# A change to a kernel

A Trainium2 kernel in raw Bass. Each change is traced through the code before it is run; then its result is given, and at the end why.

## The inputs

From the reference program:

~~~python
kernel_name = 'mk_prb_d1_jaxref_r8_934f95'
_drawn_inputs = setup_inputs
def setup_inputs(seed: int=0):
    np.random.seed(seed)
    _w = jnp.asarray
    def _L0_attn_setup():
        import jax, jax.numpy as jnp
        import numpy as np
        D_MODEL, H, DK, DV = (128, 16, 64, 64)
        key = jax.random.key(seed)
        ks = jax.random.split(key, 9)
        s = lambda fan_in: 1.0 / np.sqrt(fan_in)
        return {'x': jax.random.normal(ks[0], (2, 256, D_MODEL), dtype=jnp.float32), 'Wq': jax.random.uniform(ks[1], (D_MODEL, H * DK), jnp.float32, -s(D_MODEL), s(D_MODEL)), 'bq': jax.random.uniform(ks[2], (H * DK,), jnp.float32, -s(D_MODEL), s(D_MODEL)), 'Wk': jax.random.uniform(ks[3], (D_MODEL, DK), jnp.float32, -s(D_MODEL), s(D_MODEL)), 'bk': jax.random.uniform(ks[4], (DK,), jnp.float32, -s(D_MODEL), s(D_MODEL)), 'Wv': jax.random.uniform(ks[5], (D_MODEL, DV), jnp.float32, -s(D_MODEL), s(D_MODEL)), 'bv': jax.random.uniform(ks[6], (DV,), jnp.float32, -s(D_MODEL), s(D_MODEL)), 'Wo': jax.random.uniform(ks[7], (H * DV, D_MODEL), jnp.float32, -s(H * DV), s(H * DV)), 'bo': jax.random.uniform(ks[8], (D_MODEL,), jnp.float32, -s(H * DV), s(H * DV))}
    _L0_attn_in = _L0_attn_setup()
    def _L0_ffn_setup():
        import jax, jax.numpy as jnp
        import numpy as np
        TOP_K = 2
        EPS = 1e-10
        key = jax.random.key(seed)
        k1, k2, k3, k4 = jax.random.split(key, 4)
        B, S, H, E = (4, 256, 128, 8)
        tokens = jax.random.normal(k1, (B, S, H), dtype=jnp.float32)
        router_w = jax.random.normal(k2, (E, H), dtype=jnp.float32) * (1.0 / np.sqrt(H))
        router_b = jax.random.normal(k3, (E,), dtype=jnp.float32) * 0.01
        expert_weights = jax.random.normal(k4, (E, H, H), dtype=jnp.float32) * (1.0 / np.sqrt(H))
        return {'tokens': tokens, 'router_w': router_w, 'router_b': router_b, 'expert_weights': expert_weights}
    _L0_ffn_in = _L0_ffn_setup()
    _d = {'L0_attn_x': _L0_attn_in['x'], 'L0_attn_Wq': _L0_attn_in['Wq'], 'L0_attn_bq': _L0_attn_in['bq'], 'L0_attn_Wk': _L0_attn_in['Wk'], 'L0_attn_bk': _L0_attn_in['bk'], 'L0_attn_Wv': _L0_attn_in['Wv'], 'L0_attn_bv': _L0_attn_in['bv'], 'L0_attn_Wo': _L0_attn_in['Wo'], 'L0_attn_bo': _L0_attn_in['bo'], 'L0_ffn_router_w': _L0_ffn_in['router_w'], 'L0_ffn_router_b': _L0_ffn_in['router_b'], 'L0_ffn_expert_weights': _L0_ffn_in['expert_weights']}
    _x0 = _d['L0_attn_x']
    _d['L0_attn_x'] = jax.random.normal(jax.random.fold_in(jax.random.key(seed), 1), (8, 512, 128), dtype=_x0.dtype)
    del _x0
    return _d
def setup_inputs(seed=0):
    import zlib
    import numpy as np
    out = dict(_drawn_inputs(seed))
    spreads = {}
    factors = {'L0_attn_Wq': 6.265,
     'L0_attn_bq': 8.0,
     'L0_attn_Wk': 6.35,
     'L0_attn_bk': 64.0,
     'L0_attn_Wv': 3.809,
     'L0_attn_bo': 3.744,
     'L0_attn_bv': 2.719}
    for name, (base, spread) in spreads.items():
        noise = np.random.default_rng([zlib.crc32(name.encode()), seed]).standard_normal(out[name].shape)
        drawn = base * np.exp(spread * noise) if base else spread * noise
        out[name] = jnp.asarray(drawn.astype(out[name].dtype))
    for name, factor in factors.items():
        out[name] = (out[name] * factor).astype(out[name].dtype)
    return out
~~~

## The kernel

This version passes the check below. Parts that the changes do not touch are left out, as marked.

~~~python
from contextlib import ExitStack
import concourse.bass as bass
from concourse import mybir
F32 = mybir.dt.float32
F32R = mybir.dt.float32r
F16 = mybir.dt.float16
I32 = mybir.dt.int32
ALU = mybir.AluOpType
ACT = mybir.ActivationFunctionType
AX = mybir.AxisListType
P = 128
B, S, D = 8, 512, 128
H, DK = 16, 64
EXPERTS = 8
T = S // P
PAIRS = H // 2
UNITS = B * H
HALF = EXPERTS // 2
VW = 2 * DK + 1
VS = VW + 1
LN_EPS = 1e-5
MOE_EPS = 1e-10
RSQRT_MAGIC = 0x5F3759DF
NEWTON = 4
EXP_TOP = 8.0
LN_EXP_TOP = 2.0794415416798357
VALUE_TOP = 1024.0
SCALE = float(DK) ** -0.5
LN_STEPS = 2 + 1 + 2 + 3 * NEWTON
GATE_STEPS = 29
# ... lines 31 to 33 left out
WQ0 = RT0 + EXPERTS
WE0 = WQ0 + H * DK
WCOLS = WE0 + EXPERTS * D
# ... lines 37 to 39 left out
CCOLS = RANK0 + EXPERTS
def live(b, h, ahead):
    return not isinstance(b, int) or 0 <= H * b + h + ahead < UNITS
def build(nc, x, weights, wo, columns, out):
    ctx = ExitStack()
    with ctx:
        def sb(name, shape, dt):
            return ctx.enter_context(nc.sbuf_tensor(name, shape, dt))
        def ps(name, shape, dt=F32):
            return ctx.enter_context(nc.psum_tensor(name, shape, dt))
        def sem(name):
            return ctx.enter_context(nc.semaphore(name))
# ... lines 52 to 83 left out
        q_lo = sb("q_lo", [P, 2, S], F32R)
# ... lines 85 to 91 left out
        recip = sb("recip", [P, 2, T], F32)
# ... lines 93 to 106 left out
        work_ps = ps("work_ps", [P, S])
        side_ps = ps("side_ps", [P, S])
# ... lines 109 to 120 left out
        router_up, logits_set, shifted_set, exp_logits_set, gate_step = (
            sem("router_up"), sem("logits_set"), sem("shifted_set"), sem("exp_logits_set"), sem("gate_step"))
        gates_set = sem("gates_set")
        experts_up, experts_step = sem("experts_up"), sem("experts_step")
        q_up, q_hi_set, q_lo_set = sem("q_up"), sem("q_hi_set"), sem("q_lo_set")
        q_full_in = [sem("q_full_in0"), sem("q_full_in1")]
        max_up, max_set = sem("max_up"), sem("max_set")
        shift_up, shift_row_set = sem("shift_up"), sem("shift_row_set")
        shift_in = [sem("shift_in0"), sem("shift_in1")]
        scores_up, exp_set, e_lo_set = sem("scores_up"), sem("exp_set"), sem("e_lo_set")
        pv_up, recip_set, o_parts_set, o_pair_set = sem("pv_up"), sem("recip_set"), sem("o_parts_set"), sem("o_pair_set")
        ot_up, ot_set = sem("ot_up"), sem("ot_set")
        wo_up, attn_set, final_up, final_set = sem("wo_up"), sem("attn_set"), sem("final_up"), sem("final_set")
        stored = sem("stored")
        def over_batches(eng, body):
            body(0)
            with eng.Fori(1, B - 1) as b:
                body(b)
            body(B - 1)
        block = ctx.enter_context(nc.Block())
        @block.sync
        def _(sp):
# ... lines 143 to 147 left out
            for i in range(1, B):
                sp.dma_start(x_sb[:, i * T * D:(i + 1) * T * D].rearrange("p (t d) -> p t d", t=T),
                             x[i].rearrange("(t p) d -> p t d", p=P)).then_inc(x_in[1] if i == 1 else x_rest_in, 16)
            sp.dma_start(wo_sb[:, :], wo).then_inc(wo_in, 16)
            def value(v):
                return v if isinstance(v, int) else sp.snap(v)
            def send_queries(j, p):
                n, m = p % 4, p % 2
                lows = value(j + 1)
                sp.wait_ge(q_lo_set, lows)
                for dst, src in ((q_full_even[0:DK, n, :], q_even[0:DK, n, :]),
                                 (q_full_even[DK:P, n, :], q_lo[0:DK, m, :]),
                                 (q_full_odd[0:DK, n, :], q_lo[DK:P, m, :]),
                                 (q_full_odd[DK:P, n, :], q_odd[DK:P, n, :])):
                    sp.dma_start(dst.bitcast(F32), src.bitcast(F32)).then_inc(q_full_in[m], 16)
            def send_shift(u, h):
                n = (h // 2) % 4
                made = value(u + 1)
                sp.wait_ge(shift_row_set, made)
                row = q_even[DK:DK + 1, n, :] if h % 2 == 0 else q_odd[0:1, n, :]
                sp.dma_start(row.bitcast(F32), shift_rows[:, h % 2, :].bitcast(F32)).then_inc(shift_in[h % 2], 16)
            def store(b):
                made, batch, column = value(b + 1), value(b), value(b * (T * D))
                sp.wait_ge(final_set, made)
                sp.dma_start(out[bass.ds(batch, 1)].rearrange("b (t p) d -> p (b t) d", p=P),
                             x_sb[:, bass.ds(column, T * D)].rearrange("p (t d) -> p t d", t=T)).then_inc(stored, 16)
            send_queries(0, 0)
            send_queries(1, 1)
            send_shift(0, 0)
            def body(b):
                for h in range(H):
                    if h == 6 and live(b, h, -H):
                        store(b - 1)
                    if live(b, h, 1):
                        send_shift(b * H + h + 1, h + 1)
                    if h % 2 == 1 and live(b, h, 3):
                        send_queries(b * PAIRS + h // 2 + 2, h // 2 + 2)
            over_batches(sp, body)
            store(B - 1)
            sp.wait_ge(stored, 16 * B)
        @block.gpsimd
        def _(pool):
            def constants(*fills):
                for n, (dst, number) in enumerate(fills):
                    nc.gpsimd.memset(dst, number).then_inc(consts_set, 1)
                    pool.wait_ge(consts_set, n + 1)
            constants((ident[:, :], 0.0), (k_lo_even[DK:P, :].bitcast(F32), 0.0), (k_lo_even[DK:DK + 1, :].bitcast(F32), 1.0),
# ... lines 195 to 198 left out
            def low_exponentials(u, h, tt):
                pool.wait_ge(exp_set, u * T + (tt + 1))
                nc.gpsimd.tensor_tensor(e_lo[:, h % 4, tt, :], e_full[:, tt, :], e_hi[:, h % 4, tt, :],
                                        ALU.subtract).then_inc(e_lo_set, 1)
            def add_parts(u, h, bank):
                pool.wait_ge(o_parts_set, u * 2 + (bank + 1))
                tiles = slice(2 * bank, 2 * bank + 2)
                head = slice((h % 2) * DK, (h % 2) * DK + DK)
                nc.gpsimd.tensor_tensor(o_pair[:, (h // 2) % 2, tiles, head], o_parts[:, h % 2, tiles, 0:DK],
                                        o_parts[:, h % 2, tiles, DK:2 * DK], ALU.add).then_inc(o_pair_set, 1)
            def slot(b, h):
                u = b * H + h
                if live(b, h, -3):
                    add_parts(u - 3, h - 3, 1)
                for tt in range(T):
                    if live(b, h, 0):
                        low_exponentials(u, h, tt)
                    if tt == 1 and live(b, h, -2):
                        add_parts(u - 2, h - 2, 0)
            def body(b):
                for h in range(H):
                    slot(b, h)
# ... lines 221 to 224 left out
        def _(act):
            act.wait_ge(w_in, 16)
            nc.scalar.activation(w_hi[:, 0:WE0], w_raw[:, 0:WE0], ACT.Copy).then_inc(w_hi_set, 1)
            def xt_high(b):
                act.wait_ge(xt_up, b + 1)
                nc.scalar.activation(xt_hi[:, :], side_ps[:, :], ACT.Copy).then_inc(xt_hi_set, 1)
            def k_high(b):
                act.wait_ge(k_up, b + 1)
                nc.scalar.activation(k_hi_next[:, :], side_ps[:, :], ACT.Identity,
                                     bias=cols[:, BK0:BK0 + 1]).then_inc(k_hi_next_set, 1)
            def k_current(b):
# ... lines 236 to 238 left out
                nc.scalar.activation(k_hi[:, :], k_hi_next[:, :].bitcast(F32), ACT.Copy).then_inc(k_hi_set, 1)
            def v_transposed(b):
                act.wait_ge(v_up, b + 1)
                nc.scalar.activation(v_t[:, :], side_ps[:, :], ACT.Identity,
                                     bias=cols[:, BV0:BV0 + 1]).then_inc(v_t_set, 1)
            def v_high(b):
                act.wait_ge(vt_up, b + 1)
                nc.scalar.activation(v_next[:, :].rearrange("p (t c) -> p t c", t=T)[:, :, 0:DK],
                                     side_ps[:, :].rearrange("p (t c) -> p t c", t=T)[:, :, 0:DK],
                                     ACT.Copy).then_inc(v_hi_set, 1)
            def v_unit_current(b):
                if live(b, 0, -H):
                    act.wait_ge(ot_set, b * PAIRS)
                act.wait_ge(v_scaled_set, b + 1)
                nc.scalar.activation(v_unit[:, :], v_unit_next[:, :], ACT.Copy).then_inc(v_unit_set, 1)
            def exp_logits(b):
                act.wait_ge(shifted_set, b + 1)
                nc.scalar.activation(probs[:, 0, :, :], logits[:, 1, :, :], ACT.Exp).then_inc(exp_logits_set, 1)
            def q_high(j, p):
                act.wait_ge(q_up, j + 1)
                for dst in (q_even, q_odd):
                    nc.scalar.activation(dst[:, p % 4, :], work_ps[:, :], ACT.Identity,
                                         bias=cols[:, BQ0 + p % PAIRS:BQ0 + p % PAIRS + 1]).then_inc(q_hi_set, 1)
            def exponentials(u, h, tt):
                act.wait_ge(scores_up, u * T + (tt + 1))
                nc.scalar.activation(e_hi[:, h % 4, tt, :], score_ps[:, tt % 2, :], ACT.Exp,
                                     scale=SCALE)
                if not (isinstance(u, int) and u == 0):
                    act.wait_ge(e_lo_set, u * T + (tt - T + 1))
                nc.scalar.activation(e_full[:, tt, :], score_ps[:, tt % 2, :], ACT.Exp,
                                     scale=SCALE).then_inc(exp_set, 1)
            def out_transposed(j, p, b):
                act.wait_ge(ot_up, j + 1)
                if p == 0:
                    act.wait_ge(v_unit_set, b + 1)
                nc.scalar.activation(o_t[:, p % PAIRS, :], work_ps[:, :], ACT.Copy,
                                     scale=v_unit[:, 0:1]).then_inc(ot_set, 1)
            def attention_out(b):
                act.wait_ge(wo_up, b + 1)
                nc.scalar.activation(attn_t[:, :], work_ps[:, :], ACT.Identity,
                                     bias=cols[:, BO0:BO0 + 1]).then_inc(attn_set, 1)
            act.wait_ge(cols_in, 16)
            act.wait_ge(consts_set, 6)
            xt_high(0)
            k_high(0)
            q_high(0, 0)
            v_transposed(0)
            q_high(1, 1)
            v_high(0)
            act.wait_ge(experts_in, 16)
            nc.scalar.activation(w_hi[:, WE0:], w_raw[:, WE0:], ACT.Copy).then_inc(w_hi_set, 1)
            exp_logits(0)
            def slot(b, h):
                u = b * H + h
                if h == 0:
                    k_current(b)
                for tt in range(T):
                    if live(b, h, 0):
                        exponentials(u, h, tt)
                    if tt == 0 and h == 4 and live(b, h, 0):
                        v_unit_current(b)
                    if tt == 1:
                        if h == 4 and live(b, h, -H):
                            attention_out(b - 1)
                        if h == 11 and live(b, h, H):
                            xt_high(b + 1)
                        if h == 12 and live(b, h, H):
                            k_high(b + 1)
                        if h == 13 and live(b, h, H):
                            v_transposed(b + 1)
                        if h == 14 and live(b, h, H):
                            v_high(b + 1)
                    if tt == 3 and h == 15 and live(b, h, H):
                        exp_logits(b + 1)
                    if tt == 2 + (h == 4) and h % 2 == 0 and live(b, h, 4):
                        q_high(b * PAIRS + h // 2 + 2, h // 2 + 2)
                    if tt == 2 and h % 2 == 1 and live(b, h, -5):
                        out_transposed(b * PAIRS + (h - 5) // 2, (h - 5) // 2, b)
            def body(b):
                for h in range(H):
                    slot(b, h)
            over_batches(act, body)
            for h in range(H, H + 4):
                slot(B - 1, h)
            attention_out(B - 1)
        @block.tensor
        def _(pe):
            work, side = [None], [None]
            def take(bank, next_reader, value):
                if bank[0] is not None:
                    pe.wait_ge(*bank[0])
                bank[0] = (next_reader, value)
            def product(dst, stationary, moving, sem_):
                (s_hi, s_lo), (m_hi, m_lo) = stationary, moving
                nc.tensor.matmul(dst, s_hi, m_hi, start=True, stop=False)
                nc.tensor.matmul(dst, s_hi, m_lo, start=False, stop=False)
                last = nc.tensor.matmul(dst, s_lo, m_hi, start=False, stop=True)
                if sem_ is not None:
                    last.then_inc(sem_, 1)
            def weight(a, n):
                return w_hi[:, a:a + n], w_lo[:, a:a + n]
            def tokens(a, n):
                return xt_hi[:, a:a + n], xt_lo[:, a:a + n]
            def transpose_xn(b):
                take(side, xt_lo_set, b + 1)
                pe.wait_ge(xn_set, b + 1)
                for t in range(T):
                    last = nc.tensor.transpose(side_ps[:, t * P:(t + 1) * P], xn[:, t, :], ident[:, :])
                last.then_inc(xt_up, 1)
            def project_k(b):
                take(side, k_lo_next_set, b + 1)
                pe.wait_ge(xt_hi_set, b + 1)
                pe.wait_ge(xt_lo_set, b + 1)
                product(side_ps[:, :], weight(KK0, 2 * DK), tokens(0, S), k_up)
            def project_v(b):
                take(side, v_t_set, b + 1)
                product(side_ps[:, :], weight(VV0, 2 * DK), tokens(0, S), v_up)
            def transpose_v(b):
                take(side, v_next_set, b + 1)
                pe.wait_ge(v_scaled_set, b + 1)
                for t in range(T):
                    last = nc.tensor.transpose(side_ps[:, t * P:(t + 1) * P], v_scaled[:, t * P:(t + 1) * P],
                                               ident[:, :])
                last.then_inc(vt_up, 1)
            def route(b):
                take(side, logits_set, b + 1)
                for t in range(T):
                    product(side_ps[:, t * EXPERTS:(t + 1) * EXPERTS], tokens(t * P, P), weight(RT0, EXPERTS),
                            router_up if t == T - 1 else None)
            def project_q(j, p, b_next):
                take(work, q_lo_set, j + 1)
                if p % PAIRS == 0:
                    pe.wait_ge(xt_hi_set, b_next + 1)
                    pe.wait_ge(xt_lo_set, b_next + 1)
                product(work_ps[:, :], weight(WQ0 + (p % PAIRS) * P, P), tokens(0, S), q_up)
            def experts(b, item):
                t, half = item // 2, item % 2
                if isinstance(b, int) and b == 0 and item == 0:
                    pe.wait_ge(w_hi_set, 2)
                    pe.wait_ge(w_lo_set, 2)
                take(side, experts_step, (b * (2 * T) + (item + 1)) * HALF)
                product(side_ps[:, :], tokens(t * P, P), weight(WE0 + half * S, S), experts_up)
            def maxima(u, h, st):
                j2 = (h // 2) % 2
                if st == 0:
                    pe.wait_ge(q_full_in[j2], q_full_value(u, h))
                if not (isinstance(u, int) and u * T + st < 2):
                    pe.wait_ge(max_set, u * T + (st - 1))
                q = q_full_even if h % 2 == 0 else q_full_odd
                k = k_hi_next if h % H < 2 else k_hi
                nc.tensor.matmul(max_ps[:, st % 2, :], q[:, (h // 2) % 4, st * P:(st + 1) * P], k[:, :],
                                 start=True, stop=True).then_inc(max_up, 1)
# ... lines 391 to 394 left out
            def shift_row(u, h):
                take(side, shift_row_set, u + 1)
                pe.wait_ge(max_set, u * T + T)
                nc.tensor.transpose(side_ps[0:T, 0:P], neg_max[:, h % 4, :], ident[:, :]).then_inc(shift_up, 1)
            def scores(u, h, tt):
                if tt == 0:
# ... lines 401 to 408 left out
            def weighted_values(u, h, st):
# ... lines 410 to 412 left out
                if st % 2 == 0 and not (isinstance(u, int) and u == 0):
                    pe.wait_ge(o_parts_set, u * 2 + (bank - 1))
                dst = pv_ps[:, bank, (st % 2) * VS:(st % 2) * VS + VW]
                for tt in range(T):
# ... lines 417 to 420 left out
                if st % 2 == 1:
                    last.then_inc(pv_up, 1)
            def transpose_out(j, p):
                take(work, ot_set, j + 1)
                pe.wait_ge(o_pair_set, j * 4 + 4)
                for t in range(T):
                    last = nc.tensor.transpose(work_ps[:, t * P:(t + 1) * P], o_pair[:, p % 2, t, :], ident[:, :])
                last.then_inc(ot_up, 1)
            def project_out(b, pairs):
                if pairs[0] == 0:
                    take(work, attn_set, b + 1)
                    pe.wait_ge(ot_set, (b + 1) * PAIRS)
                    pe.wait_ge(wo_in, 16)
                for p in pairs:
                    last = nc.tensor.matmul(work_ps[:, :], wo_sb[:, p * D:(p + 1) * D], o_t[:, p, :],
                                            start=(p == 0), stop=(p == PAIRS - 1))
                if p == PAIRS - 1:
                    last.then_inc(wo_up, 1)
            def transpose_final(b):
                take(work, final_set, b + 1)
                pe.wait_ge(attn_set, b + 1)
                for t in range(T):
                    last = nc.tensor.transpose(work_ps[:, t * P:(t + 1) * P], attn_t[:, t * P:(t + 1) * P],
                                               ident[:, :])
                last.then_inc(final_up, 1)
# ... lines 446 to 448 left out
            pe.wait_ge(w_lo_set, 1)
            project_k(0)
            project_q(0, 0, 0)
            project_v(0)
            project_q(1, 1, 0)
            transpose_v(0)
            route(0)
            pe.wait_ge(k_hi_next_set, 1)
            for u in (0, 1):
                for st in range(T):
                    maxima(u, u, st)
            shift_row(0, 0)
            def slot(b, h):
# ... lines 462 to 471 left out
                for tt in range(T):
                    if live(b, h, 0):
                        scores(u, h, tt)
                    if live(b, h, -2) and not (h == 0 and tt == 0):
                        weighted_values(u - 2, h - 2, tt)
                    if tt == 0 and live(b, h, 1):
                        shift_row(u + 1, h + 1)
                    if live(b, h, 2):
                        maxima(u + 2, h + 2, tt)
                    if tt == 0:
                        if h == 4 and live(b, h, -H):
                            project_out(b - 1, range(0, PAIRS // 2))
                        if h == 6 and live(b, h, -H):
                            transpose_final(b - 1)
                    if tt == 1:
                        if h == 4 and live(b, h, -H):
                            project_out(b - 1, range(PAIRS // 2, PAIRS))
                        if 3 <= h < 3 + EXPERTS and live(b, h, 0):
                            experts(b, h - 3)
                        if h == 11 and live(b, h, H):
                            transpose_xn(b + 1)
                        if h == 12 and live(b, h, H):
                            project_k(b + 1)
                        if h == 13 and live(b, h, H):
                            project_v(b + 1)
                        if h == 14 and live(b, h, H):
                            transpose_v(b + 1)
                        if h == 15 and live(b, h, H):
                            route(b + 1)
                    if tt == 2 + (h == 4) and h % 2 == 0 and live(b, h, 4):
                        project_q(b * PAIRS + h // 2 + 2, h // 2 + 2, b + 1)
                    if tt == 2 and h % 2 == 1 and live(b, h, -5):
                        transpose_out(b * PAIRS + (h - 5) // 2, (h - 5) // 2)
            def body(b):
                if isinstance(b, int) and b == 0:
                    work[0], side[0] = (q_lo_set, 2), (shift_row_set, 1)
                else:
                    work[0], side[0] = (ot_set, b * PAIRS - 2), (logits_set, b + 1)
                for h in range(H):
                    slot(b, h)
            over_batches(pe, body)
            for h in range(H, H + 4):
                slot(B - 1, h)
            project_out(B - 1, range(PAIRS))
            transpose_final(B - 1)
        @block.vector
        def _(dve):
            gate = [0, 0]
# ... lines 520 to 525 left out
            def ln_statistics(b):
# ... lines 527 to 538 left out
                dve.wait_ge(ln_step, first + 3)
            def ln_guess(b):
                first = b * LN_STEPS + 3
                nc.vector.tensor_scalar(half_bits[:, :], var_eps[:, :].bitcast(I32), 1, None,
                                        ALU.arith_shift_right).then_inc(ln_step, 1)
                dve.wait_ge(ln_step, first + 1)
                nc.vector.tensor_scalar(guess[:, 0, :], half_bits[:, :], -1.0, float(RSQRT_MAGIC), ALU.mult,
                                        ALU.add).then_inc(ln_step, 1)
                dve.wait_ge(ln_step, first + 2)
            def ln_newton(b, n):
                first = b * LN_STEPS + 5 + 3 * n
                y, y_next = guess[:, n, :].bitcast(F32), guess[:, n + 1, :].bitcast(F32)
                nc.vector.tensor_tensor(newton[:, 0, :], y, y, ALU.mult).then_inc(ln_step, 1)
                dve.wait_ge(ln_step, first + 1)
                nc.vector.scalar_tensor_tensor(out=newton[:, 1, :], in0=newton[:, 0, :], scalar=-0.5, in1=var_eps[:, :],
                                               op0=ALU.mult, op1=ALU.mult).then_inc(ln_step, 1)
                dve.wait_ge(ln_step, first + 2)
                nc.vector.scalar_tensor_tensor(out=y_next, in0=newton[:, 1, :], scalar=1.5, in1=y,
                                               op0=ALU.add, op1=ALU.mult).then_inc(ln_step, 1)
                dve.wait_ge(ln_step, first + 3)
            def normalise(b):
# ... lines 560 to 563 left out
            def low_weights(n, a, z):
                dve.wait_ge(w_hi_set, n)
                nc.vector.tensor_tensor(w_lo[:, a:z], w_raw[:, a:z], w_hi[:, a:z].bitcast(F32),
                                        ALU.subtract).then_inc(w_lo_set, 1)
            def xt_low(b):
                dve.wait_ge(xt_hi_set, b + 1)
                nc.vector.tensor_tensor(xt_lo[:, :], side_ps[:, :], xt_hi[:, :].bitcast(F32),
                                        ALU.subtract).then_inc(xt_lo_set, 1)
            def k_low(b):
                dve.wait_ge(k_hi_next_set, b + 1)
                nc.vector.scalar_tensor_tensor(out=k_lo_next[:, :], in0=side_ps[:, :], scalar=cols[:, BK0:BK0 + 1],
                                               in1=k_hi_next[:, :].bitcast(F32), op0=ALU.add,
                                               op1=ALU.subtract).then_inc(k_lo_next_set, 1)
# ... lines 577 to 582 left out
            def scale_v(b):
                dve.wait_ge(v_t_set, b + 1)
                nc.vector.tensor_reduce(v_absmax[:, :], v_t[:, :], AX.X, ALU.max,
                                        apply_absolute_value=True).then_inc(v_step, 1)
                dve.wait_ge(v_step, b * 3 + 1)
                nc.vector.tensor_scalar(v_unit_next[:, :], v_absmax[:, :], 1e-30, 1.0 / VALUE_TOP, ALU.max,
                                        ALU.mult).then_inc(v_step, 1)
                dve.wait_ge(v_step, b * 3 + 2)
                nc.vector.reciprocal(v_scale[:, :], v_unit_next[:, :]).then_inc(v_step, 1)
                dve.wait_ge(v_step, b * 3 + 3)
                nc.vector.tensor_scalar(v_scaled[:, :], v_t[:, :], v_scale[:, 0:1], None,
                                        ALU.mult).then_inc(v_scaled_set, 1)
            def v_low(b):
                dve.wait_ge(v_hi_set, b + 1)
                nxt = v_next[:, :].rearrange("p (t c) -> p t c", t=T)
                nc.vector.tensor_tensor(nxt[:, :, DK:2 * DK],
                                        side_ps[:, :].rearrange("p (t c) -> p t c", t=T)[:, :, 0:DK],
                                        nxt[:, :, 0:DK], ALU.subtract).then_inc(v_next_set, 1)
# ... lines 601 to 604 left out
            def shift_logits(b):
                dve.wait_ge(router_up, b + 1)
                bias = cols[:, RB0:RB0 + EXPERTS].rearrange("p (o e) -> p o e", o=1).broadcast_to([P, T, EXPERTS])
                nc.vector.tensor_tensor(logits[:, 0, :, :],
                                        side_ps[:, 0:T * EXPERTS].rearrange("p (t e) -> p t e", t=T),
                                        bias, ALU.add).then_inc(logits_set, 1)
                dve.wait_ge(logits_set, b + 1)
                gate[:] = b, 0
                step(nc.vector.tensor_reduce(small[:, 0, :], logits[:, 0, :, :], AX.X, ALU.max))
                nc.vector.tensor_tensor(logits[:, 1, :, :], logits[:, 0, :, :], wide(small[:, 0, :]),
                                        ALU.subtract).then_inc(shifted_set, 1)
# ... lines 616 to 621 left out
            def row(i):
                return small[:, i, :]
# ... lines 624 to 633 left out
            def gates_second(b):
                choose(1, probs[:, 2, :, :], row(5))
# ... lines 636 to 642 left out
            def gates_factor(b):
# ... lines 644 to 648 left out
                step(nc.vector.tensor_tensor(row(17), row(10), row(15), ALU.mult))
            def gates_spread(b):
                step(nc.vector.tensor_tensor(gate_parts[:, 0, :, :], onehot[:, 0, :, :], wide(row(16)), ALU.mult))
                step(nc.vector.tensor_tensor(gate_parts[:, 1, :, :], onehot[:, 1, :, :], wide(row(17)), ALU.mult))
                nc.vector.tensor_tensor(gates[:, :, :], gate_parts[:, 0, :, :], gate_parts[:, 1, :, :],
                                        ALU.add).then_inc(gates_set, 1)
                dve.wait_ge(gates_set, b + 1)
                assert gate[1] == GATE_STEPS, gate
            def experts(b, item):
                t, half = item // 2, item % 2
                dve.wait_ge(experts_up, b * (2 * T) + (item + 1))
                acc = x_sb[:, bass.ds((b * T + t) * D, D)]
                for e in range(HALF):
                    done = (b * (2 * T) + item) * HALF + e
                    if not (isinstance(done, int) and done == 0):
                        dve.wait_ge(experts_step, done)
                    nc.vector.scalar_tensor_tensor(
                        out=acc, in0=side_ps[:, e * D:(e + 1) * D],
                        scalar=gates[:, t, half * HALF + e:half * HALF + e + 1],
                        in1=acc, op0=ALU.mult, op1=ALU.add).then_inc(experts_step, 1)
            def q_low(j, p):
                dve.wait_ge(q_hi_set, j * 2 + 2)
                nc.vector.scalar_tensor_tensor(out=q_lo[:, p % 2, :], in0=work_ps[:, :],
                                               scalar=cols[:, BQ0 + p % PAIRS:BQ0 + p % PAIRS + 1],
                                               in1=q_even[:, p % 4, :].bitcast(F32), op0=ALU.add,
                                               op1=ALU.subtract).then_inc(q_lo_set, 1)
            def maxima(u, h, st):
                dve.wait_ge(max_up, u * T + (st + 1))
                nc.vector.tensor_reduce(neg_max[:, h % 4, st:st + 1], max_ps[:, st % 2, :], AX.X, ALU.max,
                                        negate=True).then_inc(max_set, 1)
            def shift_row(u, h):
                dve.wait_ge(shift_up, u + 1)
                nc.vector.tensor_scalar(shift_rows[:, h % 2, :], side_ps[0:T, 0:P], LN_EXP_TOP / SCALE, None,
                                        ALU.add).then_inc(shift_row_set, 1)
            def normalise_out(u, h, bank):
                dve.wait_ge(pv_up, u * 2 + (bank + 1))
                src = pv_ps[:, bank, 0:2 * VS].rearrange("p (t c) -> p t c", t=2)
                tiles = slice(2 * bank, 2 * bank + 2)
                r = recip[:, h % 2, tiles]
                nc.vector.reciprocal(r.rearrange("p (t o) -> p t o", o=1), src[:, :, 2 * DK:VW]).then_inc(recip_set, 1)
                dve.wait_ge(recip_set, u * 2 + (bank + 1))
                if not (isinstance(u, int) and u < 2):
                    dve.wait_ge(o_pair_set, u * 2 + (bank - 3))
                nc.vector.tensor_tensor(o_parts[:, h % 2, tiles, :], src[:, :, 0:2 * DK],
                                        r.rearrange("p (t o) -> p t o", o=1).broadcast_to([P, 2, 2 * DK]),
                                        ALU.mult).then_inc(o_parts_set, 1)
            def final(b):
                dve.wait_ge(final_up, b + 1)
                acc = x_sb[:, bass.ds(b * (T * D), T * D)]
                nc.vector.tensor_tensor(acc, work_ps[:, :], acc, ALU.add).then_inc(final_set, 1)
            dve.wait_ge(x_in[0], 16)
            ln_statistics(0)
# ... lines 701 to 711 left out
            xt_low(0)
            k_low(0)
            q_low(0, 0)
            scale_v(0)
            q_low(1, 1)
            v_low(0)
            for st in range(T):
                maxima(0, 0, st)
            shift_logits(0)
            for st in range(T):
                maxima(1, 1, st)
            shift_row(0, 0)
            def slot(b, h):
                u = b * H + h
                if h == 0:
                    k_current(b)
                if h == 2 and live(b, h, 0):
                    v_current(b)
                if live(b, h, -3):
                    normalise_out(u - 3, h - 3, 1)
                if live(b, h, 1):
                    shift_row(u + 1, h + 1)
                for tt in range(T):
                    if live(b, h, 2):
                        maxima(u + 2, h + 2, tt)
                    if tt == 0:
                        if live(b, h, -2):
                            normalise_out(u - 2, h - 2, 0)
                        if h == 6 and live(b, h, -H):
                            final(b - 1)
                        if h == 0:
                            gates_softmax(b)
                        if h == 1 and live(b, h, 0):
                            gates_weights(b)
                        if h == 8 and live(b, h, H):
                            ln_newton(b + 1, 0)
                            ln_newton(b + 1, 1)
                    if tt == 1:
                        if h % 2 == 1 and live(b, h, 3):
                            q_low(b * PAIRS + h // 2 + 2, h // 2 + 2)
                        if 3 <= h < 3 + EXPERTS and live(b, h, 0):
                            experts(b, h - 3)
                        if h == 0:
                            gates_first(b)
                    if tt == 2:
                        if h == 1 and live(b, h, 0):
                            gates_factor(b)
                            if isinstance(b, int) and b == 0:
                                low_weights(2, WE0, WCOLS)
                        if h == 2 and live(b, h, 0):
                            gates_spread(b)
                        if h == 7 and live(b, h, H):
                            dve.wait_ge(*((x_in[1], 16) if isinstance(b, int) else (x_rest_in, 16 * (B - 2))))
                            ln_statistics(b + 1)
                        if h == 8 and live(b, h, H):
                            ln_newton(b + 1, 2)
                            ln_newton(b + 1, 3)
                        if h == 9 and live(b, h, H):
                            normalise(b + 1)
                        if h == 11 and live(b, h, H):
                            xt_low(b + 1)
                        if h == 12 and live(b, h, H):
                            k_low(b + 1)
                        if h == 13 and live(b, h, H):
                            scale_v(b + 1)
                        if h == 14 and live(b, h, H):
                            v_low(b + 1)
                        if h == 15 and live(b, h, H):
                            shift_logits(b + 1)
                    if tt == 3:
                        if h == 0:
                            gates_second(b)
                        if h == 7 and live(b, h, H):
                            ln_guess(b + 1)
            def body(b):
                for h in range(H):
                    slot(b, h)
            over_batches(dve, body)
            for h in range(H, H + 4):
                slot(B - 1, h)
            final(B - 1)
_OUT = (B, S, D)
def kernel(**inputs):
    import numpy as np
    import concourse.bacc as bacc
# ... lines 797 to 801 left out
    columns = np.concatenate([
        g["bq"].reshape(PAIRS, P).T, np.tile(g["bk"], 2)[:, None], np.tile(g["bv"], 2)[:, None], g["bo"][:, None],
# ... lines 804 to 808 left out
    args = [nc.dram_tensor(f"in_{n}", a.shape, F32, kind="ExternalInput").ap() for n, a in arrays.items()]
    args.append(nc.dram_tensor("out_0", _OUT, F32, kind="ExternalOutput").ap())
# ... lines 811 to 814 left out
~~~

## The check

Each version is built for the chip and then run in the instruction-level simulator with its race detector on. The run must end, and the outputs must be finite and agree with the reference within bounds. A version can fail by a data race, a semaphore race, a deadlock, NaN or inf, wrong values, a read of memory that it has not written, or a refusal by the build. The simulator fills memory that was never written with NaN and refuses most reads of bytes that still belong to an earlier tile.

## Change 1, to the kernel above

~~~diff
--- before.py
+++ after.py
@@ -21,6 +21,7 @@
 LN_EPS = 1e-5
 MOE_EPS = 1e-10
 RSQRT_MAGIC = 0x5F3759DF
+SIDE_PAIR = 4
 NEWTON = 4
 EXP_TOP = 8.0
 LN_EXP_TOP = 2.0794415416798357
@@ -132,6 +133,8 @@
         ot_up, ot_set = sem("ot_up"), sem("ot_set")
         wo_up, attn_set, final_up, final_set = sem("wo_up"), sem("attn_set"), sem("final_up"), sem("final_set")
         stored = sem("stored")
+        def q_bank(p):
+            return side_ps if p == SIDE_PAIR else work_ps
         def over_batches(eng, body):
             body(0)
             with eng.Fori(1, B - 1) as b:
@@ -173,14 +176,15 @@
                              x_sb[:, bass.ds(column, T * D)].rearrange("p (t d) -> p t d", t=T)).then_inc(stored, 16)
             send_queries(0, 0)
             send_queries(1, 1)
+            send_queries(2, 2)
             send_shift(0, 0)
             def body(b):
                 for h in range(H):
-                    if h == 6 and live(b, h, -H):
+                    if h == 5 and live(b, h, -H):
                         store(b - 1)
                     if live(b, h, 1):
                         send_shift(b * H + h + 1, h + 1)
-                    if h % 2 == 1 and live(b, h, 3):
+                    if h % 2 == 0 and live(b, h, 4) and not (isinstance(b, int) and b == 0 and h == 0):
                         send_queries(b * PAIRS + h // 2 + 2, h // 2 + 2)
             over_batches(sp, body)
             store(B - 1)
@@ -257,7 +261,7 @@
             def q_high(j, p):
                 act.wait_ge(q_up, j + 1)
                 for dst in (q_even, q_odd):
-                    nc.scalar.activation(dst[:, p % 4, :], work_ps[:, :], ACT.Identity,
+                    nc.scalar.activation(dst[:, p % 4, :], q_bank(p)[:, :], ACT.Identity,
                                          bias=cols[:, BQ0 + p % PAIRS:BQ0 + p % PAIRS + 1]).then_inc(q_hi_set, 1)
             def exponentials(u, h, tt):
                 act.wait_ge(scores_up, u * T + (tt + 1))
@@ -285,6 +289,7 @@
             v_transposed(0)
             q_high(1, 1)
             v_high(0)
+            q_high(2, 2)
             act.wait_ge(experts_in, 16)
             nc.scalar.activation(w_hi[:, WE0:], w_raw[:, WE0:], ACT.Copy).then_inc(w_hi_set, 1)
             exp_logits(0)
@@ -295,30 +300,31 @@
                 for tt in range(T):
                     if live(b, h, 0):
                         exponentials(u, h, tt)
-                    if tt == 0 and h == 4 and live(b, h, 0):
+                    if tt == 0 and h == 3 and live(b, h, 0):
                         v_unit_current(b)
                     if tt == 1:
-                        if h == 4 and live(b, h, -H):
+                        if h == 10 and live(b, h, H):
+                            xt_high(b + 1)
+                        if h == 11 and live(b, h, H):
+                            k_high(b + 1)
+                        if h == 12 and live(b, h, H):
+                            v_transposed(b + 1)
+                        if h == 13 and live(b, h, H):
+                            v_high(b + 1)
+                    if tt == 3:
+                        if h == 3 and live(b, h, -H):
                             attention_out(b - 1)
-                        if h == 11 and live(b, h, H):
-                            xt_high(b + 1)
-                        if h == 12 and live(b, h, H):
-                            k_high(b + 1)
-                        if h == 13 and live(b, h, H):
-                            v_transposed(b + 1)
                         if h == 14 and live(b, h, H):
-                            v_high(b + 1)
-                    if tt == 3 and h == 15 and live(b, h, H):
-                        exp_logits(b + 1)
-                    if tt == 2 + (h == 4) and h % 2 == 0 and live(b, h, 4):
-                        q_high(b * PAIRS + h // 2 + 2, h // 2 + 2)
-                    if tt == 2 and h % 2 == 1 and live(b, h, -5):
-                        out_transposed(b * PAIRS + (h - 5) // 2, (h - 5) // 2, b)
+                            exp_logits(b + 1)
+                    if tt == 2 + (h == 3) and h % 2 == 1 and live(b, h, 5):
+                        q_high(b * PAIRS + (h + 1) // 2 + 2, (h + 1) // 2 + 2)
+                    if tt == 2 and h % 2 == 0 and live(b, h, -4):
+                        out_transposed(b * PAIRS + (h - 4) // 2, (h - 4) // 2, b)
             def body(b):
                 for h in range(H):
                     slot(b, h)
             over_batches(act, body)
-            for h in range(H, H + 4):
+            for h in range(H, H + 3):
                 slot(B - 1, h)
             attention_out(B - 1)
         @block.tensor
@@ -366,11 +372,11 @@
                     product(side_ps[:, t * EXPERTS:(t + 1) * EXPERTS], tokens(t * P, P), weight(RT0, EXPERTS),
                             router_up if t == T - 1 else None)
             def project_q(j, p, b_next):
-                take(work, q_lo_set, j + 1)
-                if p % PAIRS == 0:
+                take(side if q_bank(p) is side_ps else work, q_lo_set, j + 1)
+                if p == PAIRS:
                     pe.wait_ge(xt_hi_set, b_next + 1)
                     pe.wait_ge(xt_lo_set, b_next + 1)
-                product(work_ps[:, :], weight(WQ0 + (p % PAIRS) * P, P), tokens(0, S), q_up)
+                product(q_bank(p)[:, :], weight(WQ0 + (p % PAIRS) * P, P), tokens(0, S), q_up)
             def experts(b, item):
                 t, half = item // 2, item % 2
                 if isinstance(b, int) and b == 0 and item == 0:
@@ -452,6 +458,7 @@
             project_v(0)
             project_q(1, 1, 0)
             transpose_v(0)
+            project_q(2, 2, 0)
             route(0)
             pe.wait_ge(k_hi_next_set, 1)
             for u in (0, 1):
@@ -478,39 +485,36 @@
                         shift_row(u + 1, h + 1)
                     if live(b, h, 2):
                         maxima(u + 2, h + 2, tt)
-                    if tt == 0:
-                        if h == 4 and live(b, h, -H):
-                            project_out(b - 1, range(0, PAIRS // 2))
-                        if h == 6 and live(b, h, -H):
-                            transpose_final(b - 1)
+                    if h == 3 and live(b, h, -H):
+                        project_out(b - 1, range(2 * tt, 2 * tt + 2))
+                    if tt == 0 and h == 5 and live(b, h, -H):
+                        transpose_final(b - 1)
                     if tt == 1:
-                        if h == 4 and live(b, h, -H):
-                            project_out(b - 1, range(PAIRS // 2, PAIRS))
-                        if 3 <= h < 3 + EXPERTS and live(b, h, 0):
-                            experts(b, h - 3)
+                        if 2 <= h < 2 + EXPERTS and live(b, h, 0):
+                            experts(b, h - 2)
+                        if h == 10 and live(b, h, H):
+                            transpose_xn(b + 1)
                         if h == 11 and live(b, h, H):
-                            transpose_xn(b + 1)
+                            project_k(b + 1)
                         if h == 12 and live(b, h, H):
-                            project_k(b + 1)
+                            project_v(b + 1)
                         if h == 13 and live(b, h, H):
-                            project_v(b + 1)
+                            transpose_v(b + 1)
                         if h == 14 and live(b, h, H):
-                            transpose_v(b + 1)
-                        if h == 15 and live(b, h, H):
                             route(b + 1)
-                    if tt == 2 + (h == 4) and h % 2 == 0 and live(b, h, 4):
-                        project_q(b * PAIRS + h // 2 + 2, h // 2 + 2, b + 1)
-                    if tt == 2 and h % 2 == 1 and live(b, h, -5):
-                        transpose_out(b * PAIRS + (h - 5) // 2, (h - 5) // 2)
+                    if tt == 2 + (h == 3) and h % 2 == 1 and live(b, h, 5):
+                        project_q(b * PAIRS + (h + 1) // 2 + 2, (h + 1) // 2 + 2, b + 1)
+                    if tt == 2 and h % 2 == 0 and live(b, h, -4):
+                        transpose_out(b * PAIRS + (h - 4) // 2, (h - 4) // 2)
             def body(b):
                 if isinstance(b, int) and b == 0:
-                    work[0], side[0] = (q_lo_set, 2), (shift_row_set, 1)
+                    work[0], side[0] = (q_lo_set, 3), (shift_row_set, 1)
                 else:
-                    work[0], side[0] = (ot_set, b * PAIRS - 2), (logits_set, b + 1)
+                    work[0], side[0] = (q_lo_set, b * PAIRS + 3), (shift_row_set, b * H + 1)
                 for h in range(H):
                     slot(b, h)
             over_batches(pe, body)
-            for h in range(H, H + 4):
+            for h in range(H, H + 3):
                 slot(B - 1, h)
             project_out(B - 1, range(PAIRS))
             transpose_final(B - 1)
@@ -668,7 +672,7 @@
                         in1=acc, op0=ALU.mult, op1=ALU.add).then_inc(experts_step, 1)
             def q_low(j, p):
                 dve.wait_ge(q_hi_set, j * 2 + 2)
-                nc.vector.scalar_tensor_tensor(out=q_lo[:, p % 2, :], in0=work_ps[:, :],
+                nc.vector.scalar_tensor_tensor(out=q_lo[:, p % 2, :], in0=q_bank(p)[:, :],
                                                scalar=cols[:, BQ0 + p % PAIRS:BQ0 + p % PAIRS + 1],
                                                in1=q_even[:, p % 4, :].bitcast(F32), op0=ALU.add,
                                                op1=ALU.subtract).then_inc(q_lo_set, 1)
@@ -680,18 +684,21 @@
                 dve.wait_ge(shift_up, u + 1)
                 nc.vector.tensor_scalar(shift_rows[:, h % 2, :], side_ps[0:T, 0:P], LN_EXP_TOP / SCALE, None,
                                         ALU.add).then_inc(shift_row_set, 1)
-            def normalise_out(u, h, bank):
-                dve.wait_ge(pv_up, u * 2 + (bank + 1))
+            def pair_of_tiles(h, bank):
                 src = pv_ps[:, bank, 0:2 * VS].rearrange("p (t c) -> p t c", t=2)
                 tiles = slice(2 * bank, 2 * bank + 2)
-                r = recip[:, h % 2, tiles]
-                nc.vector.reciprocal(r.rearrange("p (t o) -> p t o", o=1), src[:, :, 2 * DK:VW]).then_inc(recip_set, 1)
+                return src, tiles, recip[:, h % 2, tiles].rearrange("p (t o) -> p t o", o=1)
+            def invert_denominators(u, h, bank):
+                dve.wait_ge(pv_up, u * 2 + (bank + 1))
+                src, _, r = pair_of_tiles(h, bank)
+                nc.vector.reciprocal(r, src[:, :, 2 * DK:VW]).then_inc(recip_set, 1)
+            def normalise_out(u, h, bank):
+                src, tiles, r = pair_of_tiles(h, bank)
                 dve.wait_ge(recip_set, u * 2 + (bank + 1))
                 if not (isinstance(u, int) and u < 2):
                     dve.wait_ge(o_pair_set, u * 2 + (bank - 3))
                 nc.vector.tensor_tensor(o_parts[:, h % 2, tiles, :], src[:, :, 0:2 * DK],
-                                        r.rearrange("p (t o) -> p t o", o=1).broadcast_to([P, 2, 2 * DK]),
-                                        ALU.mult).then_inc(o_parts_set, 1)
+                                        r.broadcast_to([P, 2, 2 * DK]), ALU.mult).then_inc(o_parts_set, 1)
             def final(b):
                 dve.wait_ge(final_up, b + 1)
                 acc = x_sb[:, bass.ds(b * (T * D), T * D)]
@@ -715,6 +722,7 @@
             scale_v(0)
             q_low(1, 1)
             v_low(0)
+            q_low(2, 2)
             for st in range(T):
                 maxima(0, 0, st)
             shift_logits(0)
@@ -728,16 +736,20 @@
                 if h == 2 and live(b, h, 0):
                     v_current(b)
                 if live(b, h, -3):
-                    normalise_out(u - 3, h - 3, 1)
+                    invert_denominators(u - 3, h - 3, 1)
                 if live(b, h, 1):
                     shift_row(u + 1, h + 1)
+                if live(b, h, -3):
+                    normalise_out(u - 3, h - 3, 1)
                 for tt in range(T):
+                    if tt == 1 and live(b, h, -2):
+                        invert_denominators(u - 2, h - 2, 0)
                     if live(b, h, 2):
                         maxima(u + 2, h + 2, tt)
+                    if tt == 1 and live(b, h, -2):
+                        normalise_out(u - 2, h - 2, 0)
                     if tt == 0:
-                        if live(b, h, -2):
-                            normalise_out(u - 2, h - 2, 0)
-                        if h == 6 and live(b, h, -H):
+                        if h == 5 and live(b, h, -H):
                             final(b - 1)
                         if h == 0:
                             gates_softmax(b)
@@ -747,10 +759,10 @@
                             ln_newton(b + 1, 0)
                             ln_newton(b + 1, 1)
                     if tt == 1:
-                        if h % 2 == 1 and live(b, h, 3):
+                        if h % 2 == 0 and live(b, h, 4) and not (isinstance(b, int) and b == 0 and h == 0):
                             q_low(b * PAIRS + h // 2 + 2, h // 2 + 2)
-                        if 3 <= h < 3 + EXPERTS and live(b, h, 0):
-                            experts(b, h - 3)
+                        if 2 <= h < 2 + EXPERTS and live(b, h, 0):
+                            experts(b, h - 2)
                         if h == 0:
                             gates_first(b)
                     if tt == 2:
@@ -758,36 +770,36 @@
                             gates_factor(b)
                             if isinstance(b, int) and b == 0:
                                 low_weights(2, WE0, WCOLS)
-                        if h == 2 and live(b, h, 0):
-                            gates_spread(b)
-                        if h == 7 and live(b, h, H):
+                        if h == 6 and live(b, h, H):
                             dve.wait_ge(*((x_in[1], 16) if isinstance(b, int) else (x_rest_in, 16 * (B - 2))))
                             ln_statistics(b + 1)
+                        if h == 7 and live(b, h, H):
+                            ln_guess(b + 1)
                         if h == 8 and live(b, h, H):
                             ln_newton(b + 1, 2)
                             ln_newton(b + 1, 3)
                         if h == 9 and live(b, h, H):
                             normalise(b + 1)
+                        if h == 10 and live(b, h, H):
+                            xt_low(b + 1)
                         if h == 11 and live(b, h, H):
-                            xt_low(b + 1)
+                            k_low(b + 1)
                         if h == 12 and live(b, h, H):
-                            k_low(b + 1)
+                            scale_v(b + 1)
                         if h == 13 and live(b, h, H):
-                            scale_v(b + 1)
+                            v_low(b + 1)
                         if h == 14 and live(b, h, H):
-                            v_low(b + 1)
-                        if h == 15 and live(b, h, H):
                             shift_logits(b + 1)
                     if tt == 3:
                         if h == 0:
                             gates_second(b)
-                        if h == 7 and live(b, h, H):
-                            ln_guess(b + 1)
+                        if h == 1 and live(b, h, 0):
+                            gates_spread(b)
             def body(b):
                 for h in range(H):
                     slot(b, h)
             over_batches(dve, body)
-            for h in range(H, H + 4):
+            for h in range(H, H + 3):
                 slot(B - 1, h)
             final(B - 1)
 _OUT = (B, S, D)
~~~

### Trace

**Step 1. Hunks in order.**
- `SIDE_PAIR = 4` and `q_bank(p)`: pair 4's query projection moves from `work_ps` to `side_ps`.
- SP: `send_queries(2, 2)` joins the prologue. The store moves to h=5. Later sends run at even h with `live(b, h, 4)`. These touch `q_lo`, `q_even`, `q_odd`, `q_full_*` and `q_full_in`.
- ACT: `q_high` reads `q_bank(p)`, and `q_high(2, 2)` joins the prologue. Next-batch work moves one slot earlier, `out_transposed` moves to even h, and `attention_out` to h=3, tt=3. The tail has 3 slots.
- PE: `project_q` uses the side or work chain, and `project_q(2, 2, 0)` joins the prologue. Experts run at h=2..9, `project_out` is spread over h=3, and the seeds of `work[0]` and `side[0]` change.
- DVE: `q_low` reads `q_bank(p)`, and `q_low(2, 2)` joins the prologue. `normalise_out` is split around `invert_denominators`. `q_low` runs at even h, tt=1. `gates_spread` moves to h=1, tt=3.

**Step 2. Pair numbering.** PE computes `(h + 1) // 2 + 2` at odd h: h=1 gives 3, h=3 gives 4, h=9 gives 7, h=11 gives 8, h=15 gives 10. DVE computes `h // 2 + 2` at even h: h=2 gives 3, h=4 gives 4, and h=0 gives 2. In a middle batch, p=10 on PE in batch b is j=8b+10, and DVE takes it as p=2, j=8(b+1)+2. These are equal. `q_bank` picks side only for p=4, which never appears as 12. In the last batch h=9 satisfies 121+5<128, while h=11 gives 128 and stops. The counts agree.

**Step 3. xt buffers.** Can `xt_high(b+1)` at h=10 overwrite `xt_hi` while it is still read? The last readers are `experts` item 7 (h=9, tt=1) and `project_q` p=7 (h=9, tt=2). Both precede `transpose_xn(b+1)` on PE. The Trainium skill (TensorE) states that matmuls start and complete in program order, so `xt_up` covers them. p=8 at h=11 waits on both xt semaphores through `if p == PAIRS`.

**Step 4. `q_lo` in steady state.** The buffer is `q_lo = sb("q_lo", [P, 2, S], F32R)`, so pair p reuses the slot of pair p-2. `q_low` waits only on `q_hi_set`. The protection for the DMA reads of pair p-2 must come through PE. For p=5, `project_q` is in slot 5, and the maxima of head 6 (pair 3) ran in slot 4 after `pe.wait_ge(q_full_in[j2], ...)` at st=0. `q_up` therefore follows the landing of pair 3's DMAs. `q_full_value` is left out; its printed role is that landing wait.

**Step 5. `q_lo` in the prologue.** Does the same chain cover pair 2? PE runs `project_q(0)`, `project_v`, `project_q(1)`, `transpose_v`, `project_q(2)`, `route`, and only then `maxima`. The first `q_full_in` wait comes after `project_q(2, 2, 0)`.

On SP, `send_queries(0, 0)` waits for `q_lo_set` 1, then issues DMAs that read `q_lo[0:DK, 0, :]` and `q_lo[DK:P, 0, :]`. On DVE, `q_low(2, 2)` waits for `q_hi_set` 6 and writes `q_lo[:, 2 % 2, :]`, the same slot 0.

The chain behind that value is ACT `q_high(2, 2)`, then `q_up` 3, then PE's `take(work, ...)` wait for `q_lo_set` 2. None of these involves a DMA completion. The left-out DVE lines 701 to 711 lie before `q_low(0, 0)`, so they cannot wait for a DMA that it enables; PE lines 446 to 448 are likewise earlier. The ACT lines between are printed and hold no such wait. The DMA's read of slot 0 and the DVE write to it are unordered. Before the change, `project_q(2, 2)` stood in slot 0, after the first maxima.

**Step 6. `q_full_in[0]` in the prologue.** `send_queries(2, 2)` adds 4×16 to `q_full_in[0]` after waiting only for `q_lo_set` 3. Pair 0's four DMAs may still be in flight. The Trainium skill (DMA) warns that two DMAs in flight on one semaphore can satisfy a wait before the first has fully landed. Pair 0's wait can thus be met by pair 2's increments. This second fault starts after the write in step 5.

**Step 7. Side chain around pair 4.** In batch 0, slot 3, tt=3, PE takes side for j=4, p=4 and leaves `(q_lo_set, 5)` as the next wait. The next side user is `shift_row(5, 5)` in slot 4, tt=0, which waits for `q_lo_set` 5.

DVE has made increments for j=0, 1, 2 in the prologue and j=3 in slot 2, for a total of 4. The fifth is `q_low(4, 4)` in slot 4, tt=1. DVE enters slot 4 with `shift_row(5, 5)`, which waits for `shift_up` 6, and that increment comes from the PE transpose just blocked. DVE waits for PE and PE waits for DVE. SP and ACT increment neither `q_lo_set` nor `shift_up`, so this is a certain hang if the run reaches slot 4.

**Step 8. Work chain.** After p=3 in slot 1, the next user in batch 0 is p=5 in slot 5. In batch b≥1, `transpose_out` at h=2, tt=2 waits for `q_lo_set` 8b+4, which DVE supplies in slot 2, tt=1. Seed `(q_lo_set, b * PAIRS + 3)` matches p=10 of the previous batch. Seed `(shift_row_set, b * H + 1)` matches the shift row for head 0, but `route` at h=14, tt=1 is followed by that chain at h=15, tt=0, so it is consumed earlier.

**Step 9. Split normalisation.** `invert_denominators` increments `recip_set`, and `normalise_out` waits for `u * 2 + (bank + 1)` before reading `recip`. For u=0, bank 0 gives 1 in slot 2 and bank 1 gives 2 in slot 3. The intervening `shift_row` touches neither buffer. The read after write is closed by that wait.

**Step 10. Tail.** `out_transposed` for pair 7 needs h=18, which `range(H, H + 3)` includes. `add_parts` for the last head is at h=18 on GpSimd. The tail is long enough.

**Step 11. Weighing.** Three faults stand: the unordered `q_lo` slot 0 write in the prologue (step 5), the shared `q_full_in[0]` counts (step 6), and the PE/DVE hang in slot 4 (step 7). The first two lie in the prologue, and the `q_lo` write precedes the extra increments because SP waits for it. The hang is certain but is reached four slots later. The expected first failure is a data race on `q_lo`, with the hang as the main alternative should the race go unreported.

Verdict before the run: it fails with a data race (chance of passing: 2 in 100).

### Result

The version failed with a data race.

~~~text
RaceCondition: Single-core race (core 0)
WRITE(q_lo) without proper synchronization with prior op READ(q_lo) that updates q_full_in0 to 32, but this WRITE only waited on q_full_in0 >= 0. The prior op is SDMA packets on HWDGE queue of SP (qSPDynamicHW) engines 0,1,2,3,4,5,6,7,8,9,10,11,12,13,14,15 (#13 on engine 0).
Prior Instruction I-66 :  SP DMACopy out=[dt.float32@q_full_even_set+131072:[[2048, 64], [1, 512]]] in=[dt.float32@q_lo_set:[[1024, 64], [1, 512]]] queue=qSPDynamicHW mode=Copy oob_is_err=True cce_op=AluOpType.bypass single_packet=False ant_dge_precooked=False  update:S[q_full_in0]+=16
Current Instruction I-6409 : DVE TensorScalarPtr wait:S[q_hi_set]>=6 out=[dt.float32r@q_lo_set:[[1024, 128], [1, 512]]] in=[dt.float32@work_ps_set:[[512, 128], [1, 512]], dt.float32@cols_set+2:[[27, 128], [1, 1]], dt.float32@q_even_set+1024:[[2048, 128], [1, 512]]] op0=AluOpType.add reverse0=False op1=AluOpType.subtract reverse1=False apply_transpose=False is_tensor_scalar_addr=False is_scalar_tensor_tensor=True is_tensor_tensor_scan=False negate_second_output=False  update:S[q_lo_set]++1
~~~

## Trying a fix

Step 5 found it: I-66, pair 0's second DMA, reads `q_lo` slot 0; I-6409, `q_low(2, 2)` with `q_hi_set` 6, overwrites it. Waiting for `q_full_in[0]` 64 before the write also cures step 6; DVE taking `q_low(4, 4)` before `shift_row` cures step 7.

~~~diff
--- before.py
+++ after.py
@@ -723,4 +723,5 @@
             q_low(1, 1)
             v_low(0)
+            dve.wait_ge(q_full_in[0], 64)
             q_low(2, 2)
             for st in range(T):
@@ -738,4 +739,6 @@
                 if live(b, h, -3):
                     invert_denominators(u - 3, h - 3, 1)
+                if h == 4:
+                    q_low(b * PAIRS + h // 2 + 2, h // 2 + 2)
                 if live(b, h, 1):
                     shift_row(u + 1, h + 1)
@@ -760,5 +763,5 @@
                             ln_newton(b + 1, 1)
                     if tt == 1:
-                        if h % 2 == 0 and live(b, h, 4) and not (isinstance(b, int) and b == 0 and h == 0):
+                        if h % 2 == 0 and h != 4 and live(b, h, 4) and not (isinstance(b, int) and b == 0 and h == 0):
                             q_low(b * PAIRS + h // 2 + 2, h // 2 + 2)
                         if 2 <= h < 2 + EXPERTS and live(b, h, 0):
~~~

Four DMAs of 16 make 64, and pair 2's sends follow `q_low(2, 2)`, so its increments come after those counted. In slot 4 the moved `q_low` needs only slot 3 of PE and ACT, so `q_lo_set` reaches 8b+5 before either engine needs the shift row. Each pair still increments once, in order. The new waits form no cycle in the printed code. The main risk is a dependency in left-out lines or another fault hidden behind these. Chance of passing: 85 in 100.

The patched version passed the check.

The patched version passed, though it was not run on a chip. The patch cures the reported race and, by the code, the faults of steps 6 and 7; no run tested its hunks apart. In the prologue DVE now stops until pair 0's four DMAs have landed. In slot 4, `shift_row` and `normalise_out` now stand behind `q_low`. Pair 4 stays on `side_ps` and pair 2 stays in the prologue.

## Why change 1 failed

The deciding rule is in the Trainium skill (DMA): only the full completion count shows that a DMA has finished. Before the change, `project_q` for pair 2 stood in slot 0, after the prologue's `maxima` had made PE wait on `q_full_in[0]`, so its `q_up` carried that order to DVE. On a chip the values could come out wrong, since DVE may overwrite low parts that the DMA has not yet read.

The trace in hindsight. The verdict before the run was right. Step 5 decided it and named the reported pair.

Step 8 is false at "the next user in batch 0 is p=5 in slot 5": `transpose_out(0, 0)` takes `work_ps` in slot 4 at tt=2, because `live(0, 4, -4)` tests `0 <= 0 < UNITS` and is true. Its wait for `q_lo_set` 4 is met in slot 2, so nothing fails.

Step 7 is inexact at "DVE enters slot 4 with `shift_row(5, 5)`": `invert_denominators(1, 1, 1)` comes first. Its wait for `pv_up` 4 is met by PE's `weighted_values` in slot 3, before `project_q` there, so the hang still follows.

The failing run settles step 5 only. Steps 6 and 7 were not run to a failure. By the code the patched version has neither: SP's wait for `q_lo_set` 3 now follows DVE's wait for `q_full_in[0]` 64, and in slot 4 `q_low` now precedes `shift_row(5, 5)`. Steps 4 and 6 leaned on the left-out `q_full_value`, and step 10 on a GpSimd tail not printed.

To carry over. When a prologue gains one more item of a two-slot buffer that DMAs read, check that some wait on the first item's full DMA completion count precedes the write that reuses its slot. When an item moves to another PSUM bank's take chain, check that its reader comes before the reader of the bank's next item on the same engine.
